# A change to a kernel

A Trainium2 kernel in raw Bass for eight cores. Each change is traced through the code before it is run; then its result is given, and at the end why.

## The inputs

From the reference program:

~~~python
kernel_name = 'mk_hybrid_d1_jaxref_1024_66d51c'
~~~

The reference program's inputs, by name, type and shape, before any split over the cores:

~~~text
L0_attn_a_x: float32 [16, 2048, 1024]
L0_attn_a_Wq: float32 [1024, 1024]
L0_attn_a_bq: float32 [1024]
L0_attn_a_Wk: float32 [1024, 1024]
L0_attn_a_bk: float32 [1024]
L0_attn_a_Wv: float32 [1024, 1024]
L0_attn_a_bv: float32 [1024]
L0_attn_a_Wo: float32 [1024, 1024]
L0_attn_a_bo: float32 [1024]
L0_attn_a_m: float32 [16]
L0_attn_b_time_decay: float32 [1024]
L0_attn_b_time_first: float32 [1024]
L0_attn_b_time_mix_k: float32 [1, 1, 1024]
L0_attn_b_time_mix_v: float32 [1, 1, 1024]
L0_attn_b_time_mix_r: float32 [1, 1, 1024]
L0_attn_b_W_key: float32 [1024, 1024]
L0_attn_b_W_value: float32 [1024, 1024]
L0_attn_b_W_receptance: float32 [1024, 1024]
L0_attn_b_W_output: float32 [1024, 1024]
L0_ffn_gate_w: float32 [16, 1024]
L0_ffn_w1: float32 [16, 1024, 512]
L0_ffn_w2: float32 [16, 512, 1024]
L0_ffn_w3: float32 [16, 1024, 512]
L0_ffn_ws1: float32 [1024, 1024]
L0_ffn_ws2: float32 [1024, 1024]
L0_ffn_ws3: float32 [1024, 1024]
~~~

## The kernel

This version passes the check below. Parts that the changes do not touch are left out, as marked.

~~~python
import numpy as np
from contextlib import ExitStack
import concourse.bass as bass
import concourse.mybir as mybir
from concourse.bass_utils import run_bass_kernel_spmd
F32 = mybir.dt.float32
BF16 = mybir.dt.bfloat16
U32 = mybir.dt.uint32
AF = mybir.ActivationFunctionType
OP = mybir.AluOpType
AX = mybir.AxisListType
D = 1024
NE = 16
# ... lines 14 to 17 left out
DM = D + 80
NSTREAM = 4
NA = 5
# ... lines 21 to 24 left out
KB = 1024
class Tick:
    def __init__(self, sem):
        self.sem = sem
# ... lines 29 to 33 left out
def build_nc(T=2048, NB=2):
    nc = bass.Bass("TRN2", target_bir_lowering=False)
    N = NB * T
    NT = N // 128
    NG = N // 512
    TB = T // 128
    GB = T // 512
    NM = (TOPK * N + NE * (TL - 1)) // TL
    NS = NM * TL
    LOGT = float(np.log(T))
    dram = lambda n, s, dt=F32, **kw: nc.dram_tensor(n, s, dt, **kw).ap()
    ext = lambda n, s, dt=F32: dram(n, s, dt, kind="ExternalInput")
    dx = ext("x", [N, D])
    dout = dram("out", [N, D], kind="ExternalOutput")
    dwq, dwk, dwv, dwo = (ext(n, [128, 8 * D]) for n in ("wq", "wk", "wv", "wo"))
    dwb = [ext(n, [128, 8 * D]) for n in ("wkey", "wval", "wrec", "wout")]
    dws = [ext(n, [128, 8 * D]) for n in ("ws1", "ws3", "ws2")]
    dwe = ext("we", [NE * 128, 12 * D])
    dgw = ext("gw", [128, 8 * NE])
    dpv = ext("pv", [128, 56])
    dbrep = ext("brep", [128, 3 * D])
    dcf = ext("cf", [128, TOK + NT])
    dcb = ext("cb", [128, 384], BF16)
    dselh = ext("selh", [16, D], BF16)
    dcv = ext("cvals", [128, 4])
    XN = [dram(f"xnorm{i}", [N, DM if i % 2 else D], BF16) for i in range(4)]
# ... lines 60 to 65 stand in the diff
    sem = lambda name: es.enter_context(nc.semaphore(name))
    sems = lambda name, k: [sem(f"{name}_{i}") for i in range(k)]
    base = 16 * KB + 128
    at = [base]
    def const(name, shape, dt=F32):
        size = int(np.prod(shape[1:])) * (2 if dt == BF16 else 4)
        t = nc.alloc_sbuf_tensor_at(name, shape, dt, offset=at[0])
        at[0] += -(-size // 32) * 32
# ... lines 74 to 78 left out
    gw = const("gw_s", [128, 8 * NE], BF16)
# ... lines 80 to 89 left out
    rm = const("rm", [128, 8, 80], BF16)
# ... lines 91 to 110 left out
    R1 = base + 17 * KB + 256
    assert at[0] <= R1, at[0]
    R2 = R1 + 64 * KB
    R4 = R2 + 64 * KB
    ZB = 8 * KB + 256
    END = 224 * KB
    def place(name, off, shape, dt=F32):
        size = int(np.prod(shape[1:])) * (2 if dt == BF16 else 4)
        assert off + size <= END, (name, off + size - END)
        return nc.alloc_sbuf_tensor_at(name, shape, dt, offset=off)
    def row(off, *items):
        out = []
        for name, k, shape, dt in items:
            size = -(-int(np.prod(shape[1:])) * (2 if dt == BF16 else 4) // 32) * 32
            out.append([place(f"{name}_{i}", off + i * size, shape, dt) for i in range(k)])
            off += k * size
        return out
    xT = [place(f"xT{g}", R1 + 8 * KB * g, [128, 8, 512], BF16) for g in range(NG)]
    wslot = [place(f"wslot{i}", R2 + 16 * KB * i, [128, 8 * D], BF16) for i in range(4)]
    wk, wv, wo, wq = wslot
    wp = [wv, wk]
    WS = [place(n, R2 + 16 * KB * i, [128, 8 * D], BF16)
          for n, i in (("ws1_s", 2), ("ws3_s", 1), ("ws2_s", 0))]
    ews = [place(f"ews{i}", at, [128, 12 * D], BF16)
           for i, at in enumerate((R2 + 48 * KB, R1, R1 + 32 * KB, R4 + ZB))]
    xTs = [place(f"xTs{i}", R1 + (24 + 32 * i) * KB, [128, 8, 512], BF16) for i in range(2)]
    wkey, wval, wrec, wout = (place(n, R2 + 16 * KB * i, [128, 8 * D], BF16)
                              for i, n in enumerate(("wkey_s", "wval_s", "wrec_s", "wout_s")))
    a_xt, a_xn, a_kb, a_sq, a_kn, a_v, (brep,), a_mt, (zero,) = row(
# ... lines 140 to 143 left out
        ("zero", 1, [128, DM], BF16))
    selh = place("selh", R4 + 60 * KB + 256, [16, D], BF16)
    q_b, q_x = row(R4, ("q_b", 2, [128, 8, 512], BF16), ("q_x", 4, [128, D], F32))
    q_sq, = row(R4 + 32 * KB, ("q_sq", 1, [128, 8, 512], BF16))
    (q_x4,), (q_r,), q_rb, q_xn = row(
        R4 + 48 * KB + 192, ("q_x4", 1, [128, D], F32), ("q_r", 1, [16, 512], F32),
        ("q_rb", 2, [16, 512], BF16), ("q_xn", 2, [128, D], BF16))
    q_x.append(q_x4)
    s_x, s_a, s_sil, s_src, (s_tmp,), (s_R,), (s_te,) = row(
        R4 + ZB, ("s_x", 3, [128, D], F32), ("s_a", 2, [128, 8, 512], BF16),
        ("s_silb", 4, [128, 512], BF16), ("s_src", 5, [128, DM], BF16),
        ("s_tmp", 1, [128, NT * 64], F32), ("s_R", 1, [128, NT * 16], F32),
        ("s_te", 1, [128, 160], F32))
    xsT, m_a, m_sil = row(R4 + ZB + 24 * KB, ("xsT", 6, [128, 8, TL], BF16),
                          ("m_a", 2, [128, 4, TL], BF16), ("m_sil", 4, [128, TL], BF16))
# ... lines 159 to 175 stand in the diff
    for i, v in enumerate([1e-5, LN2_10, CAP]):
        nc.const_aps.register(F32, v, cvals[:, i:i + 1])
# ... lines 178 to 184 stand in the diff
    s_sg = sem("s_sg")
    s_bar = {e: sem("s_bar_" + e) for e in ("pe", "act", "dve", "pool", "sp")}
    s_dve = sem("s_dve_own")
    s_act = sem("s_act_own")
    s_xnT = sems("s_xnT", NG)
    s_xt = sems("s_xt", 3)
    s_st = sem("s_lnstat")
    s_xn = sem("s_xn")
    s_xns = sems("s_xn_stored", 2)
# ... lines 194 to 203 left out
    s_wpd = sem("s_wp_dve")
    s_qps = sem("s_qps")
    s_qsq = sem("s_qsq")
    s_ssps = sem("s_ssps")
    s_ssm = sem("s_ssm")
    s_qr = sem("s_qr")
# ... lines 210 to 217 stand in the diff
    s_rE = sem("s_rE")
    s_asps = sem("s_assign_ps")
    s_asg = sem("s_assign")
    s_sw = sems("s_ws", 3)
    s_sh1 = sem("s_sh1")
    s_sh3 = sem("s_sh3")
    s_ssil = sem("s_ssil")
# ... lines 225 to 236 stand in the diff
    s_we = sems("s_we", NSTREAM)
    s_xsT = sems("s_xsT", 6)
    s_mh = sem("s_mh")
    s_msil = sem("s_msil")
    s_masl = sem("s_masl")
    s_yps = sem("s_yps")
# ... lines 243 to 249 stand in the diff
    s_sv = sem("s_saved")
    s_xg = sem("s_xg")
    s_xg0 = sem("s_xg0")
    s_mixd = sem("s_mixd")
    s_mix = sem("s_mix")
    s_kvr = sem("s_kvr")
# ... lines 256 to 274 left out
    s_cy = sems("s_cy", 4)
    s_cu = sem("s_cu")
    s_cz = sem("s_cz")
    def ln_b(j):
        return 2 * NT + j
    def ln_f(i):
        return 3 * NT + i
    NB4 = NG - NA
    late = [tuple(range(8 + 8 * k if k < 2 else 12 + 4 * k, 12 + 8 * k if k < 2 else 16 + 4 * k))
            for k in range(NB4)]
    is_late = [any(j in r for r in late) for j in range(NT)]
    tiles_c = []
    for j in range(NT):
        before = sum(is_late[:j])
        tiles_c.append(4 * NA + before if is_late[j] else j - before)
    def late_h(j):
        if j < 8:
            return (2 * j, 2 * j + 1)
# ... lines 293 to 303 stand in the diff
            if other != me:
                eng.wait_ge(s_bar[other], n)
    def order(n):
        run = -(-NM // NSTREAM)
        return n % NSTREAM * run + n // NSTREAM
    def loads(f, n):
        return f * len(range(n % NSTREAM, NM, NSTREAM)) + n // NSTREAM + 1
    def stored(eng, L):
        eng.wait_ge(s_xns[L % 2], 16 * (L // 2 + 1))
    def tensor_program(t):
        mm = t.matmul
        def attn_a_kv():
            t.wait_ge(s_wa["wk"], 16)
            for i in range(NT):
# ... lines 318 to 320 left out
                for kv, w in ((0, wk), (1, wv)):
                    J = 2 * i + kv
                    if J == 1:
                        t.wait_ge(s_wa["wv"], 16)
# ... lines 325 to 346 left out
        def fold_wo():
            t.wait_ge(s_wa["wo"], 16)
            for b in range(NB):
                t.wait_ge(s_mt, b + 1)
                for p in range(8):
# ... lines 352 to 357 left out
                    for n in range(2):
                        for h in range(2):
                            r = 64 * h
                            m = mm(ps[r:r + 64, (2 * (J % 3) + n) * 512:(2 * (J % 3) + n + 1) * 512],
                                   a_mt[b][r:r + 64, 64 * p:64 * p + 64],
                                   wo[r:r + 64, p * D + n * 512: p * D + (n + 1) * 512],
# ... lines 364 to 367 left out
        def q_mm(g):
            for p in range(8):
# ... lines 370 to 374 left out
                for kb in range(8):
                    m = mm(bank(Q % 2), wq[:, kb * D + p * 128: kb * D + (p + 1) * 128],
# ... lines 377 to 398 left out
                   start=True, stop=True).then_inc(s_bc, 1)
        def gate(g, xg, out, first):
            for c in range(4):
                for kb in range(8):
                    m = mm(out[:, c * 16:(c + 1) * 16], xg[:, kb, c * 128:(c + 1) * 128],
                           gw[:, kb * 16:(kb + 1) * 16], start=c == 0 and kb == 0, stop=kb == 7,
# ... lines 405 to 412 stand in the diff
                if O >= 2:
                    t.wait_ge(s_x1, O - 1)
                for n in range(2):
                    for kb in range(8):
                        m = mm(bank(4 + 2 * (O % 2) + n),
                               q_b[g % 2][:, kb, c * 128:(c + 1) * 128],
                               wp[g // GB][:, kb * D + n * 512: kb * D + (n + 1) * 512],
# ... lines 420 to 444 left out
        def shared(f, g0, g1):
            ws1, ws3, ws2 = WS
            def src(g):
                return xT[g] if g < NA else xTs[xq(g) % 2]
            def xq(g):
                return g - NA if f == 0 else g - NG + NB4
            def mm1(g):
                if g >= NA:
# ... lines 453 to 465 left out
            def mm2(g):
# ... lines 467 to 469 left out
                for c in range(4):
                    Z = 4 * g + c
                    if Z >= 2:
                        t.wait_ge(s_z, Z - 1)
                    if Z % NT == 1:
                        t.wait_ge(s_asg, 3 * f + 1)
                    for n in range(2):
                        for ib in range(8):
                            m = mm(bank(4 + 2 * (Z % 2) + n),
# ... lines 479 to 492 left out
        def experts(f):
            def mm1(i):
                t.wait_ge(s_xsT[i % 6], 16 * (i // 6 + 1))
                n = i % NM
                t.wait_ge(s_we[n % NSTREAM], 16 * loads(f, n))
                w, x = ews[n % NSTREAM], xsT[i % 6]
                for ib in range(4):
# ... lines 500 to 502 left out
                    for k in range(2):
                        for kb in range(8):
                            c0 = kb * D + k * 512 + ib * 128
                            m = mm(bank(H % 4)[:, k * TL:(k + 1) * TL], w[:, c0:c0 + 128],
# ... lines 507 to 509 left out
            def mm2(i):
                w = ews[i % NM % NSTREAM]
# ... lines 512 to 526 left out
        def attn_b():
            t.wait_ge(s_wb, 16 * 3)
            def kvr(g):
                for p in range(8):
# ... lines 531 to 535 left out
                        t.wait_ge(s_mix, 24 * g + 24)
                    for k, w in enumerate((wkey, wval, wrec)):
                        for kb in range(8):
                            m = mm(bank(3 * (J % 2) + k),
                                   w[:, kb * D + p * 128: kb * D + (p + 1) * 128],
                                   b_mix[k][:, kb, :], start=kb == 0, stop=kb == 7)
# ... lines 542 to 548 stand in the diff
                        O = 8 * g + 2 * c + n
                        if O >= 2:
                            t.wait_ge(s_x3, O - 1)
                        if n == 0 and c == 0 and g > 1:
                            t.wait_ge(s_rL, NG + g - 1)
                        for kb in range(8):
                            m = mm(bank(6 + n), b_y[g % 2][:, kb, c * 128:(c + 1) * 128],
                                   wout[:, kb * D + n * 512: kb * D + (n + 1) * 512],
                                   start=kb == 0, stop=kb == 7)
                        m.then_inc(s_bo, 1)
            def gate_b(g, last):
# ... lines 560 to 563 left out
                gate(g, xn4T, bank(6), g)
            for st in range(NG + 2):
                if st < NG:
                    kvr(st)
                if 1 <= st <= NG:
                    out(st - 1)
                if st >= 2:
                    gate_b(st - 2, min(st, NG))
# ... lines 572 to 575 left out
        shared(0, 0, NA)
# ... lines 577 to 579 left out
        shared(0, NA, NG)
# ... lines 581 to 583 left out
        shared(1, NG, NG + NA)
# ... lines 585 to 587 left out
        shared(1, NG + NA, 2 * NG)
        barrier(t, "pe", 8)
    def scalar_program(s):
        own = Tick(s_act)
        act = s.activation
        def norm(L, x, xn, dst):
            r = lnr[:, 4 * (L % 4):4 * (L % 4) + 4]
            v = mv[:, 4 * (L % 4):4 * (L % 4) + 4]
            s.wait_ge(s_st, L + 1)
            n = own.on(act(r[:, 0:1], v[:, 1:2], AF.Ln, bias=1e-5))
            s.wait_ge(s_act, n)
            n = own.on(act(r[:, 1:2], r[:, 0:1], AF.Exp, scale=-0.5))
            s.wait_ge(s_act, n)
            n = own.on(act(r[:, 2:3], v[:, 2:3], AF.Identity, scale=r[:, 1:2]))
            s.wait_ge(s_act, n)
            if L >= 2:
                stored(s, L - 2)
            act(xn[:, :], x[:, :], AF.Identity, scale=r[:, 1:2], bias=r[:, 2:3]).then_inc(s_xn, 1)
            s.wait_ge(s_xn, L + 1)
            s.dma_start(dst, xn[:, :]).then_inc(s_xns[L % 2], 16)
        def rows(i):
            return slice(i * 128, (i + 1) * 128)
# ... lines 610 to 615 left out
        def attn_a_kv():
            s.wait_ge(s_cv, 16)
            for i in range(8):
                norm(i, a_xt[i % 3], a_xn[i % 2], XN[0][rows(i), :])
            head_scales()
            for i in range(NT):
# ... lines 622 to 630 left out
                if i + 8 < NT:
                    norm(i + 8, a_xt[(i + 8) % 3], a_xn[i % 2], XN[0][rows(i + 8), :])
# ... lines 633 to 644 left out
        def attn_a_out():
# ... lines 646 to 663 left out
            for g in range(NG):
                if g + 1 < NG:
                    q(g + 1)
                for c in range(4):
                    O = 4 * g + c
                    norm(NT + O, q_x[O % 5], q_xn[O % 2], XN[1][rows(O), 0:D])
# ... lines 670 to 672 left out
        def softexp(R):
            s.wait_ge(s_rL, R + 1)
# ... lines 675 to 679 left out
            act(s_sil[H % 4][:, :], bank(2 * (H % 2)), AF.Silu).then_inc(s_ssil, 1)
        def shared(f, g0, g1):
            for H in range(8 * g0, 8 * g1):
                sil_s(H)
        def combine(f):
            for j in range(NT):
# ... lines 686 to 692 stand in the diff
                    H = 4 * i + ib
                    s.wait_ge(s_mh, H + 1)
                    if H >= 4:
                        s.wait_ge(s_masl, H - 3)
                    act(m_sil[ib][:, :], bank(H % 4)[:, 0:TL], AF.Silu).then_inc(s_msil, 1)
            sil(f * NM)
# ... lines 699 to 707 left out
        def attn_b():
            def restore_o(J):
                g, p = J // 8, J % 8
                if p == 0 and g % GB == 0:
                    s.wait_ge(s_st0, g // GB + 1)
# ... lines 713 to 716 left out
                act(b_O[J % 3][:, 0:1], b_st[:, p, 0:1], AF.Identity).then_inc(s_rO, 1)
            def restore_pq(J):
                if J >= 2:
                    s.wait_ge(s_den, J - 1)
                act(b_PQ[J % 2][:, :, 0], b_st[:, J % 8, 1:3], AF.Identity).then_inc(s_rPQ, 1)
            def save(J):
                s.wait_ge(s_sec, J + 1)
                act(b_st[:, J % 8, 0:1], b_O[J % 3][:, 512:513], AF.Identity)
                act(b_st[:, J % 8, 1:3], b_PQ[J % 2][:, :, 512], AF.Identity).then_inc(s_sv, 1)
            def wkv(g):
                for p in range(10):
                    J = 8 * g + p
                    if p < 8:
# ... lines 730 to 734 left out
                        b, aa, ee, er = b_b[J % 3], b_aa[J % 2], b_ee[J % 3], b_er[J % 2]
# ... lines 736 to 751 left out
                    if 1 <= p <= 8:
# ... lines 753 to 755 left out
                        act(b_den[K % 2][:, :], b_den[K % 2][:, :], AF.Ln).then_inc(s_lden, 1)
                    if p >= 2:
                        K = J - 2
                        s.wait_ge(s_lsum, K + 1)
                        act(b_den[K % 2][:, :], b_den[K % 2][:, :], AF.Exp,
                            scale=-1.0).then_inc(s_rec, 1)
# ... lines 762 to 768 stand in the diff
                if 1 <= st <= NG:
                    norm4(st - 1)
                if st >= 2:
                    softexp(NG + st - 2)
        attn_a_kv()
        fold_wo()
        attn_a_out()
        barrier(s, "act", 1)
        shared(0, 0, NA)
# ... lines 778 to 784 left out
        shared(1, NG, NG + NA)
# ... lines 786 to 790 left out
    def vector_program(v):
        own = Tick(s_dve)
        tt_, ts_, stt, red = v.tensor_tensor, v.tensor_scalar, v.scalar_tensor_tensor, v.tensor_reduce
# ... lines 794 to 796 left out
        def stats(L, x):
            st = bst[:, 12 * (L % 2):12 * (L % 2) + 12]
            m = mv[:, 4 * (L % 4):4 * (L % 4) + 4]
            v.bn_stats(st[:, 0:6], x[:, 0:512])
            chain(v.bn_stats(st[:, 6:12], x[:, 512:1024]))
            if L >= 4:
                v.wait_ge(s_xn, L - 3)
            chain(v.bn_aggr(m[:, 0:2], st))
            ts_(m[:, 2:3], m[:, 0:1], -1.0, 0.0, OP.mult, OP.add).then_inc(s_st, 1)
        def head_scales():
            v.wait_ge(s_const, 16 * 4)
            chain(v.tensor_copy(rm[:, :, 64:65], cf[:, PCOL:PCOL + 1]
# ... lines 809 to 815 left out
        def attn_a_kv():
# ... lines 817 to 828 left out
            chain(v.memset(rm[:, :, :], 0.0))
# ... lines 830 to 863 left out
        def attn_a_out():
# ... lines 865 to 876 left out
            def bias(O):
                x = q_x[O % 5]
                v.wait_ge(s_xa[O % 5], 16 * (O // 5 + 1))
# ... lines 880 to 903 left out
        def route(R, g, f, psum):
            v3 = lambda a, b: a.rearrange("p (t e) -> p t e", e=b)
            L, E, S = v3(rL[:, :], 16), v3(rE[:, :], 16), v3(rS[:, :], 16)
            lg = v3(psum[:, 0:64], 16)
            one = lambda a: a.rearrange("p (t o) -> p t o", o=1)
            v.wait_ge(s_gps, R + 1)
            chain(red(r4[:, 0:4], lg, AX.X, OP.max))
            tt_(L, lg, one(r4[:, 0:4]).broadcast_to((128, 4, 16)), OP.subtract).then_inc(s_rL, 1)
            v.wait_ge(s_rE, R + 1)
# ... lines 913 to 928 left out
            keep = rrk[:, :].rearrange("p (a o) -> p a o", o=1).broadcast_to((128, 16, 4))
            chain(tt_(rL[:, :].rearrange("p (a e) -> p a e", e=4),
                      rS[:, :].rearrange("p (a e) -> p a e", e=4), keep, OP.mult))
# ... lines 932 to 940 left out
            oh = OH[:, g * 256:(g + 1) * 256].rearrange("p (t j e) -> p t j e", t=4, j=4)
            ids = rid[:, :].rearrange("p (t j o) -> p t j o", t=4, o=1).broadcast_to((128, 4, 4, 16))
            io = cf[:, IOTA:IOTA + 16].rearrange("p (o k e) -> p o k e", o=1, k=1)
            chain(tt_(oh, ids, io.broadcast_to((128, 4, 4, 16)), OP.is_equal))
            mk = v3(MK[:, g * 64:(g + 1) * 64], 16)
            m2, m3 = v3(rGT[:, :], 16), v3(rEQ[:, :], 16)
# ... lines 947 to 954 stand in the diff
            chain(stt(m3, oh[:, :, 3, :], 3.0, m2, OP.mult, OP.add))
            tt_(row[:, :, 0:16], m3, one(cf[:, TOK + 4 * g:TOK + 4 * g + 4])
                .broadcast_to((128, 4, 16)), OP.add)
            chain(v.tensor_copy(row[:, :, 16:32], S))
            chain(tt_(S, S, row[:, :, 16:32], OP.subtract))
            chain(v.tensor_copy(row[:, :, 32:48], S))
            chain(tt_(S, S, row[:, :, 32:48], OP.subtract))
            v.tensor_copy(row[:, :, 48:64], S).then_inc(s_rm, 1)
# ... lines 963 to 971 left out
        def assign(f):
# ... lines 973 to 1002 left out
            chain(ts_(te, te, float(NE - 1), 0.0, OP.min, OP.add))
# ... lines 1004 to 1008 left out
            chain(v.memset(eq.rearrange("p (s k) -> p s k", s=NSTREAM)[:, :, 0:1], 0.0))
# ... lines 1010 to 1028 left out
        def shared(f, g0, g1):
            assign(f)
            for ib in range(8):
                asl_s(8 * g0 + ib)
            for g in range(g0, g1):
                if g + 1 < g1:
                    for ib in range(8):
# ... lines 1036 to 1053 stand in the diff
                if is_late[j]:
                    Z = f * NT + tiles_c[j]
                    v.wait_ge(s_zps, Z + 1)
                    tt_(x[:, :], x[:, :], bank(4 + 2 * (Z % 2), 2), OP.add).then_inc(s_z, 1)
                    v.wait_ge(s_z, Z + 1)
                v.wait_ge(s_cu, w + 1)
                tt_(x[:, :], x[:, :], y[:, 2 * D:3 * D], OP.add).then_inc(s_cz, 1)
                if f == 0:
                    v.wait_ge(s_cz, w + 1)
                    stats(ln_b(j), x)
# ... lines 1064 to 1100 left out
        def attn_b():
            def first(J):
                p = J % 8
                O, b, ee = b_O[J % 3], b_b[J % 3], b_ee[J % 3]
# ... lines 1105 to 1111 left out
                v.tensor_tensor_scan(O[:, 1:513], wdec[:, p:p + 1].broadcast_to((128, 512)), k,
                                     b_st[:, p, 0:1], OP.add, OP.max).then_inc(s_o, 1)
# ... lines 1114 to 1118 left out
            def second(J):
                p = J % 8
                PQ, b, aa, ee = b_PQ[J % 2], b_b[J % 3], b_aa[J % 2], b_ee[J % 3]
# ... lines 1122 to 1125 left out
                chain(tt_(b_bv[:, :], b[:, :], vv, OP.mult))
# ... lines 1127 to 1129 left out
                tt_(b_num[J % 3][:, :], ee[:, :], vv, OP.mult).then_inc(s_kvrf, 1)
# ... lines 1131 to 1133 left out
                v.tensor_tensor_scan(PQ[:, 0, 1:513], aa[:, :], b_bv[:, :], b_st[:, p, 1:2],
                                     OP.mult, OP.add)
                v.tensor_tensor_scan(PQ[:, 1, 1:513], aa[:, :], b[:, :], b_st[:, p, 2:3],
                                     OP.mult, OP.add).then_inc(s_sec, 1)
            def wkv(g):
                if g % GB == 0:
                    if g > 0:
                        v.wait_ge(s_sv, 8 * g)
                    v.memset(b_st[:, :, 0:1], -1e38)
                    v.memset(b_st[:, :, 1:3], 0.0).then_inc(s_st0, 1)
                    v.wait_ge(s_st0, g // GB + 1)
# ... lines 1145 to 1149 left out
            def mixes(g):
                if g > 0:
                    v.wait_ge(s_kvr, 24 * g)
                for p in range(8):
                    n = 8 * g + p
                    v.wait_ge(s_mixd, n + 1)
                    for k, tm in enumerate((TMK, TMV, TMR)):
                        stt(b_mix[k][:, p, :], b_d[n % 2][:, :], pv[:, tm + p:tm + p + 1],
                            XG[:, p, 15:527], OP.mult, OP.add).then_inc(s_mix, 1)
# ... lines 1159 to 1166 stand in the diff
                        tt_(x[:, n * 512:(n + 1) * 512], x[:, n * 512:(n + 1) * 512],
                            bank(6 + n), OP.add).then_inc(s_x3, 1)
                    v.wait_ge(s_x3, 2 * i + 2)
                    stats(ln_f(i), x)
            mixes(0)
            for st in range(NG + 2):
                if st < NG:
                    wkv(st)
                if 1 <= st <= NG:
                    x3(st - 1)
                if st + 1 < NG:
                    mixes(st + 1)
                if st >= 2:
                    route(NG + st - 2, st - 2, 1, bank(6))
# ... lines 1181 to 1184 left out
        shared(0, 0, NA)
# ... lines 1186 to 1192 left out
        shared(1, NG, NG + NA)
        barrier(v, "dve", 6)
        experts(1)
        barrier(v, "dve", 7)
        combine(1)
        barrier(v, "dve", 8)
    def gpsimd_program(g):
        r_ns, r_we, r_y = (g.alloc_register(n) for n in
                           ("last_sorted_row", "last_weight_row", "last_result"))
# ... lines 1202 to 1210 stand in the diff
            src = XN[1 + 2 * f]
            end = (f + 1) * NT
            def fetch(n):
                if n >= 5:
                    g.wait_ge(s_sc[n % 5], 64 * (n // 5))
                i = n % NT
# ... lines 1217 to 1221 left out
            for n in range(f * NT, end):
                if n + 2 < end:
                    fetch(n + 2)
                g.wait_ge(s_src_ld[n % 5], 16 * (n // 5 + 1))
                for j in range(4):
                    J = 4 * (n % NT) + j
# ... lines 1228 to 1233 stand in the diff
        def experts(f):
            for n in range(NM):
                i = f * NM + n
                for h in range(2):
                    g.wait_ge(s_y[h], i + 1)
                    g.indirect_dma_start(
                        Y, bass.IndirectOffsetOnAxis(yi[i % 4][:, h:h + 1], 0),
                        m_y[2 * h + i % 2][:, :], None, bounds_check=r_y,
# ... lines 1242 to 1248 stand in the diff
            g.memset(XG[:, :, 0:16], 0.0).then_inc(s_xg0, 1)
        def combine(f):
            if f == 0:
                clear()
            for j in range(NT):
                w = f * NT + j
                y = cy[w % 4]
# ... lines 1256 to 1258 left out
                if f == 0 and j == NT - 6:
                    g.wait_ge(s_zps, NT)
                    for w, d in ((wkey, dwb[0]), (wval, dwb[1]), (wrec, dwb[2])):
                        g.dma_start(w[:, :], d).then_inc(s_wb, 16)
        def attn_b():
            def steps(q):
                g.wait_ge(s_xg, 16 * (q + 1))
                for p in range(8):
# ... lines 1267 to 1269 left out
                    g.tensor_tensor(b_d[n % 2][:, :], XG[:, p, 16:528], XG[:, p, 15:527],
                                    OP.subtract).then_inc(s_mixd, 1)
            def wkv(q):
                for p in range(10):
                    J = 8 * q + p
                    if p < 8:
                        O = b_O[J % 3]
# ... lines 1277 to 1280 left out
                        g.tensor_tensor(b_aa[J % 2][:, :], O[:, 0:512], O[:, 1:513],
                                        OP.subtract).then_inc(s_aa, 1)
                    if p >= 2:
# ... lines 1284 to 1286 left out
                        g.tensor_tensor(b_den[K % 2][:, :], b_den[K % 2][:, :], b_er[K % 2][:, :],
                                        OP.add).then_inc(s_lsum, 1)
                    if 1 <= p <= 8:
                        K = J - 1
                        PQ = b_PQ[K % 2]
# ... lines 1292 to 1295 left out
                        g.tensor_tensor(b_num[K % 3][:, :], b_num[K % 3][:, :], PQ[:, 0, 0:512],
                                        OP.add)
                        g.tensor_tensor(b_den[K % 2][:, :], b_ee[K % 3][:, :], PQ[:, 1, 0:512],
                                        OP.add).then_inc(s_den, 1)
                    if p >= 2:
                        K = J - 2
                        g.wait_ge(s_rec, K + 1)
                        if K >= 16:
# ... lines 1304 to 1310 stand in the diff
                    g.wait_ge(s_mix, 24 * (st + 1))
                    clear()
# ... lines 1313 to 1321 stand in the diff
        g.dma_start(wq[:, :], dwq).then_inc(s_wa["wq"], 16)
# ... lines 1323 to 1342 stand in the diff
        barrier(g, "pool", 4)
        attn_b()
        g.wait_ge(s_kvr, 24 * NG)
        for k in range(3):
            g.dma_start(WS[k][:, :], dws[k]).then_inc(s_sw[k], 16)
# ... lines 1348 to 1359 stand in the diff
        barrier(g, "pool", 8)
    def sync_program(sp):
        rows = lambda i: slice(i * 128, (i + 1) * 128)
        zdone = [0]
        def zfill(k):
            while zdone[0] < min(k, NM):
                z = zdone[0]
                for h in range(2):
# ... lines 1368 to 1377 stand in the diff
                    stored(sp, 4 * g + c)
                sp.dma_start_transpose(xT[g][:, :, :],
                                       XN[0][g * 512:(g + 1) * 512, :]).then_inc(s_xnT[g], 16)
            for i in range(3, NT):
                if i >= 3:
                    sp.wait_ge(s_xn, i - 2)
                sp.dma_start(a_xt[i % 3][:, :], dx[rows(i), :]).then_inc(s_xt[i % 3], 16)
# ... lines 1385 to 1393 left out
        def attn_a_out():
            sp.wait_ge(s_mt, NB)
            def load(i):
                if i >= 5:
                    sp.wait_ge(s_xas[i % 5], 16 * (i // 5))
                    sp.wait_ge(s_xn, NT + i - 4)
                sp.dma_start(q_x[i % 5][:, :], dx[rows(i), :]).then_inc(s_xa[i % 5], 16)
            for i in range(4):
                load(i)
            for i in range(NT):
                sp.wait_ge(s_x1, i + 1)
                sp.dma_start(XR[0][rows(i), :], q_x[i % 5][:, :]).then_inc(s_xas[i % 5], 16)
                if i + 4 < NT:
                    load(i + 4)
                zfill(NT - 8 + (NM - NT + 8) * (i + 1) // NT)
                if i % 4 == 3:
                    g = i // 4
                    for c in range(4):
# ... lines 1412 to 1425 stand in the diff
                sp.wait_ge(s_sh3, 8 * (xts(q - 2) + 1))
            sp.dma_start_transpose(xTs[q % 2][:, :, :],
                                   XN[1 + 2 * (g // NG)][g % NG * 512:(g % NG + 1) * 512, 0:D]
# ... lines 1429 to 1464 stand in the diff
                    sp.wait_ge(s_cz, w - 3)
                sp.dma_start(cy[w % 4][:, :].rearrange("p (k d) -> p k d", d=D),
                             Yt[tiles_c[j]]).then_inc(s_cy[w % 4], 16)
            turn(q0)
            for j in range(2):
# ... lines 1470 to 1483 stand in the diff
                    turn(q0 + 2)
                if f == 0 and j == 10:
                    for i in range(4):
# ... lines 1487 to 1494 stand in the diff
        def experts(f):
            def meta(n):
                i = f * NM + n
                r0 = order(n) * TL
                if i >= 4:
                    sp.wait_ge(s_sel, i - 3)
                sp.dma_start(xm[i % 4][:, :, :],
                             XS[r0:r0 + TL, D:DM].rearrange("(h p) m -> p h m", p=128)
# ... lines 1503 to 1518 left out
        def attn_b():
            def tiles(g):
                sp.wait_ge(s_mix, 24 * g)
                if g % GB == 0:
                    sp.wait_ge(s_xg0, g // GB + 1)
                    sp.dma_start_transpose(XG[:, :, 16:528],
                                           XN[2][g * 512:(g + 1) * 512, :]).then_inc(s_xg, 16)
                else:
                    sp.dma_start_transpose(XG[:, :, :],
                                           XN[2][g * 512 - 16:(g + 1) * 512, :]).then_inc(s_xg, 16)
# ... lines 1529 to 1542 stand in the diff
                    sp.wait_ge(s_gps, NG + g)
                sp.dma_start_transpose(xn4T[:, :, :],
# ... lines 1545 to 1562 stand in the diff
        for d, src in ((pv, dpv), (cf, dcf), (cb, dcb), (selh, dselh)):
            sp.dma_start(d[:, :], src).then_inc(s_const, 16)
        attn_a_kv()
        attn_a_out()
        barrier(sp, "sp", 1)
        shared(0, 0, NA)
# ... lines 1569 to 1575 left out
        shared(1, NG, NG + NA)
# ... lines 1577 to 1592 left out
def host_pack(inp, T, N, NM):
# ... lines 1594 to 1596 left out
    m = dict(wq=_pk(f32("attn_a_Wq")), wk=_pk(f32("attn_a_Wk")), wv=_pk(f32("attn_a_Wv")),
             wo=_pk(f32("attn_a_Wo")), wkey=_pk(f32("attn_b_W_key").T),
             wval=_pk(f32("attn_b_W_value").T), wrec=_pk(f32("attn_b_W_receptance").T),
             wout=_pk(f32("attn_b_W_output").T), ws1=_pk(f32("ffn_ws1")),
             ws3=_pk(f32("ffn_ws3")), ws2=_pk(f32("ffn_ws2")), gw=_pk(f32("ffn_gate_w").T))
    w1, w2, w3 = f32("ffn_w1"), f32("ffn_w2"), f32("ffn_w3")
    m["we"] = np.concatenate([np.concatenate(
        [_pk(np.concatenate([w1[e], w3[e]], axis=1)), _pk(w2[e])], axis=1) for e in range(NE)])
# ... lines 1605 to 1614 left out
    NT = N // 128
# ... lines 1616 to 1631 left out
    m.update(cf=cf, cb=cb.astype(bf), cvals=cv, selh=selh.astype(bf))
    return m
def kernel(**inp):
    x = np.asarray(inp["L0_attn_a_x"], dtype=np.float32)
    B, T = x.shape[:2]
    NB = B // 8
    m = host_pack(inp, T, NB * T, (TOPK * NB * T + NE * (TL - 1)) // TL)
# ... lines 1639 to 1649 left out
~~~

## The check

Each version is built for the chip and then run in the instruction-level simulator with its race detector on. The run must end, and the outputs must be finite and agree with the reference within bounds. A version can fail by a data race, a semaphore race, a deadlock, NaN or inf, wrong values, a read of memory that it has not written, or a refusal by the build. The simulator fills memory that was never written with NaN and refuses most reads of bytes that still belong to an earlier tile.

## Change 1, to the kernel above

~~~diff
--- before.py
+++ after.py
@@ -60,6 +60,7 @@
     XR = [dram(f"xres{i}", [N, D]) for i in range(2)]
     XZ = dram("xffn", [N, D])
     X2 = dram("xmid", [N, D])
+    WE = dram("we16", [NE * 128, 12 * D], BF16)
     XS = dram("xsort", [NS, DM], BF16)
     Y = dram("ytok", [TOPK * N, D])
     es = ExitStack()
@@ -159,17 +160,18 @@
     m_y = [place(f"m_y_{i}", R1 + (24, 28, 56, 60)[i] * KB, [128, D], F32) for i in range(4)]
     cy = [place(f"c_y_{i}", at, [128, 4 * D], F32)
           for i, at in enumerate((R1, R1 + 32 * KB, R2 + 48 * KB, R4 + ZB + 32 * KB))]
+    s_x += [place(f"s_x_{i}", R1 + (8 + 4 * i) * KB, [128, D], F32) for i in (3, 4)]
     c_xn = [place(f"c_xn_{i}", R4 + ZB + (48 + 2 * i) * KB, [128, D], BF16) for i in range(2)]
-    b_mix, b_y, b_x2, b_xn, b_num = row(
+    b_mix, b_y, b_x2, b_num = row(
         R1, ("b_mix", 3, [128, 8, 512], BF16), ("b_y", 2, [128, 8, 512], BF16),
-        ("b_x2", 3, [128, D], F32), ("b_xn", 2, [128, D], BF16), ("b_num", 3, [128, 512], F32))
-    (XG,), (xn4T,), b_O, b_PQ, b_d, b_b, b_aa, b_ee, (b_bv,), b_er, b_den, (b_st,) = row(
+        ("b_x2", 4, [128, D], F32), ("b_num", 3, [128, 512], F32))
+    (XG,), (xn4T,), b_O, b_PQ, b_d, b_b, b_aa, b_ee, (b_bv,), b_er, b_den, (b_st,), b_xn = row(
         R4, ("XG", 1, [128, 8, 528], BF16), ("xn4T", 1, [128, 8, 512], BF16),
         ("b_O", 3, [128, 520], F32), ("b_PQ", 2, [128, 2, 520], F32),
         ("b_d", 2, [128, 512], BF16), ("b_b", 3, [128, 512], F32),
         ("b_aa", 2, [128, 512], F32), ("b_ee", 3, [128, 512], F32), ("b_bv", 1, [128, 512], F32),
         ("b_er", 2, [128, 512], F32), ("b_den", 2, [128, 512], F32),
-        ("b_st", 1, [128, 8, 4], F32))
+        ("b_st", 1, [128, 8, 4], F32), ("b_xn", 2, [128, D], BF16))
     ps = es.enter_context(nc.psum_tensor("ps", [128, 8 * 512], F32))
     def bank(i, n=1):
         return ps[:, i * 512:(i + n) * 512]
@@ -178,7 +180,6 @@
     s_const = sem("s_const")
     s_cv = sem("s_cvals")
     s_brep = sem("s_brep")
-    s_gw = sem("s_gw")
     s_wa = {n: sem("s_load_" + n) for n in ("wk", "wv", "wo", "wq")}
     s_zero = sem("s_zero")
     s_zfill = sem("s_zfill")
@@ -210,8 +211,8 @@
     s_qn = sem("s_qn")
     s_bc = sem("s_bc")
     s_ops = sem("s_ops")
-    s_xa = sems("s_xa", 5)
-    s_xas = sems("s_xa_stored", 5)
+    s_xa = sems("s_tile_loaded", 5)
+    s_xas = sems("s_tile_stored", 5)
     s_x1 = sem("s_x1")
     s_gps = sem("s_gps")
     s_rL = sem("s_rL")
@@ -225,12 +226,11 @@
     s_sasl = sem("s_sasl")
     s_zps = sem("s_zps")
     s_z = sem("s_z")
-    s_sx = sems("s_sx", 3)
-    s_sxs = sems("s_sx_stored", 3)
     s_src_ld = sems("s_src", 5)
     s_sc = sems("s_scat", 5)
     s_rm = sem("s_rowmeta")
-    s_rms = sems("s_rowmeta_stored", 2)
+    s_rmp = sems("s_rowmeta_a", 2)
+    s_rms = sems("s_rowmeta_b", 2)
     s_xm = sems("s_xm", 4)
     s_sel = sem("s_sel")
     s_pad = sem("s_pad")
@@ -243,7 +243,7 @@
     s_y = sems("s_y", 2)
     s_yst = sems("s_y_stored", 2)
     s_wb = sem("s_wb")
-    s_wo = sem("s_wout")
+    s_wc = sem("s_copied")
     s_st0 = sem("s_state0")
     s_rO = sem("s_restored_o")
     s_rPQ = sem("s_restored_pq")
@@ -293,11 +293,27 @@
         if 12 <= j < 16:
             return (2 * j - 8, 2 * j - 7)
         return ()
-    UA = 4 * NA + NT
+    CR, BR = 5, 4
     def xts(q):
         return NA + q if q < NB4 else NG + q - NB4
-    def rows_a(k):
-        return len(range(k, NT, 5))
+    USES = (("a", NT, 5), ("s0", 4 * NA, 3), ("c0", NT, CR), ("b", NT, BR), ("s1", 4 * NA, 3), ("c1", NT, CR))
+    RING = {name: size for name, count, size in USES}
+    def ring(stage, i):
+        k, n = i % RING[stage], 0
+        for name, count, size in USES:
+            if name == stage:
+                return k, n + i // size
+            if k < size:
+                n += len(range(k, count, size))
+    def emptied(eng, stage):
+        total = [0] * 5
+        for name, count, size in USES:
+            for k in range(size):
+                total[k] += len(range(k, count, size))
+            if name == stage:
+                break
+        for k in range(RING[stage]):
+            eng.wait_ge(s_xas[k], 16 * total[k])
     def barrier(eng, me, n):
         eng.drain().then_inc(s_bar[me], 1)
         for other in ("pe", "act", "dve", "pool", "sp"):
@@ -405,8 +421,7 @@
                            skip_group_check=True)
             m.then_inc(s_gps, 1)
         def attn_a_out():
-            t.wait_ge(s_wa["wq"], 16)
-            t.wait_ge(s_gw, 16)
+            t.wait_ge(s_wa["wq"], 32)
             t.wait_ge(s_const, 16 * 4)
             def out(g, c):
                 O = 4 * g + c
@@ -542,7 +557,7 @@
                         m.then_inc(s_kvr, 1)
             def out(g):
                 if g == 0:
-                    t.wait_ge(s_wo, 16)
+                    t.wait_ge(s_wa["wo"], 32)
                 t.wait_ge(s_yw, 8 * g + 8)
                 for c in range(4):
                     for n in range(2):
@@ -686,7 +701,7 @@
                 for h in late_h(j):
                     sil_s(8 * (f * NG + NA) + h)
                 if f == 0:
-                    norm(ln_b(j), s_x[(4 * NA + j) % 3], c_xn[j % 2], XN[2][rows(tiles_c[j]), :])
+                    norm(ln_b(j), s_x[j % CR], c_xn[j % 2], XN[2][rows(tiles_c[j]), :])
         def experts(f):
             def sil(i):
                 for ib in range(4):
@@ -762,7 +777,7 @@
             def norm4(g):
                 for c in range(4):
                     i = 4 * g + c
-                    norm(ln_f(i), b_x2[i % 3], b_xn[i % 2], XN[3][rows(i), 0:D])
+                    norm(ln_f(i), b_x2[i % BR], b_xn[i % 2], XN[3][rows(i), 0:D])
             for st in range(NG + 2):
                 if st < NG:
                     wkv(st)
@@ -947,8 +962,8 @@
             tt_(m2, oh[:, :, 0, :], oh[:, :, 1, :], OP.add)
             chain(tt_(m3, oh[:, :, 2, :], oh[:, :, 3, :], OP.add))
             chain(tt_(mk, m2, m3, OP.add))
-            if R >= 2:
-                v.wait_ge(s_rms[R % 2], 16 * (R // 2))
+            if g >= 2:
+                v.wait_ge((s_rms if f else s_rmp)[g % 2], 16 * (g // 2))
             row = rm[:, 4 * (R % 2):4 * (R % 2) + 4, :]
             chain(tt_(S, S, mk, OP.mult))
             chain(stt(m2, oh[:, :, 2, :], 2.0, oh[:, :, 1, :], OP.mult, OP.add))
@@ -1036,18 +1051,18 @@
                         asl_s(8 * (g + 1) + ib)
                 for c in range(4):
                     Z = 4 * g + c
-                    u = f * UA + Z - f * NT
-                    v.wait_ge(s_sx[u % 3], 16 * (u // 3 + 1))
+                    k, n = ring(f"s{f}", Z - f * NT)
+                    v.wait_ge(s_xa[k], 16 * (n + 1))
                     v.wait_ge(s_zps, Z + 1)
-                    tt_(s_x[u % 3][:, :], s_x[u % 3][:, :], bank(4 + 2 * (Z % 2), 2),
+                    tt_(s_x[k][:, :], s_x[k][:, :], bank(4 + 2 * (Z % 2), 2),
                         OP.add).then_inc(s_z, 1)
         def combine(f):
             for j in range(NT):
                 for h in late_h(j):
                     asl_s(8 * (f * NG + NA) + h)
-                u, w = f * UA + 4 * NA + j, f * NT + j
-                x, y = s_x[u % 3], cy[w % 4]
-                v.wait_ge(s_sx[u % 3], 16 * (u // 3 + 1))
+                (k, n), w = ring(f"c{f}", j), f * NT + j
+                x, y = s_x[k], cy[w % 4]
+                v.wait_ge(s_xa[k], 16 * (n + 1))
                 v.wait_ge(s_cy[w % 4], 16 * (w // 4 + 1))
                 chain(tt_(x[:, :], x[:, :], y[:, 0:D], OP.add))
                 chain(tt_(x[:, :], x[:, :], y[:, D:2 * D], OP.add))
@@ -1159,8 +1174,9 @@
             def x3(g):
                 for c in range(4):
                     i = 4 * g + c
-                    x = b_x2[i % 3]
-                    v.wait_ge(s_xa[i % 3], 16 * (rows_a(i % 3) + i // 3 + 1))
+                    k, m = ring("b", i)
+                    x = b_x2[k]
+                    v.wait_ge(s_xa[k], 16 * (m + 1))
                     for n in range(2):
                         O = 2 * i + n
                         v.wait_ge(s_bo, O + 1)
@@ -1202,9 +1218,9 @@
         g.reg_mov(r_ns, NS - 1)
         g.reg_mov(r_we, NE * 128 - 1)
         g.reg_mov(r_y, TOPK * N - 1)
-        def load_expert(n):
+        def load_expert(f, n):
             t = order(n)
-            g.indirect_dma_start(ews[n % NSTREAM][:, :], None, dwe,
+            g.indirect_dma_start(ews[n % NSTREAM][:, :], None, WE if f else dwe,
                                  bass.IndirectOffsetOnAxis(li[:, t:t + 1], 0), bounds_check=r_we,
                                  oob_is_err=False).then_inc(s_we[n % NSTREAM], 16)
         def scatter(f):
@@ -1228,6 +1244,10 @@
                     g.indirect_dma_start(
                         XS, bass.IndirectOffsetOnAxis(pos[:, J:J + 1], 0), s_src[n % 5][:, :], None,
                         bounds_check=r_ns, oob_is_err=False).then_inc(s_sc[n % 5], 16)
+        def carry(q):
+            g.wait_ge(s_rm, q + 1)
+            g.dma_start(XN[1][q * 512:(q + 1) * 512, D:DM].rearrange("(c p) m -> p c m", p=128),
+                        rm[:, 4 * (q % 2):4 * (q % 2) + 4, :]).then_inc(s_rmp[q % 2], 16)
         def scattered(f):
             for k in range(5):
                 g.wait_ge(s_sc[k], 64 * len(range(k, (f + 1) * NT, 5)))
@@ -1242,7 +1262,7 @@
                         oob_is_err=False).then_inc(s_yst[i % 2], 16)
                 if n + NSTREAM < NM:
                     g.wait_ge(s_yps, 2 * i + 2)
-                    load_expert(n + NSTREAM)
+                    load_expert(f, n + NSTREAM)
             for k in range(2):
                 g.wait_ge(s_yst[k], 32 * len(range(k, (f + 1) * NM, 2)))
         def clear():
@@ -1304,7 +1324,11 @@
                             g.wait_ge(s_bo, 8 * (q - 1))
                         g.tensor_tensor(b_y[q % 2][:, K % 8, :], b_num[K % 3][:, :],
                                         b_den[K % 2][:, :], OP.mult).then_inc(s_yw, 1)
-            g.dma_start(wout[:, :], dwb[3]).then_inc(s_wo, 16)
+            def copy(st):
+                for e in range(NE * st // NG, NE * (st + 1) // NG):
+                    r = slice(e * 128, (e + 1) * 128)
+                    g.dma_start(WE[r, :], dwe[r, :]).then_inc(s_wc, 16)
+            g.dma_start(wout[:, :], dwb[3]).then_inc(s_wa["wo"], 16)
             steps(0)
             for st in range(NG):
                 if st + 1 < NG and (st + 1) % GB == 0:
@@ -1313,9 +1337,10 @@
                 wkv(st)
                 if st + 1 < NG:
                     steps(st + 1)
+                copy(st)
         g.dma_start(wk[:, :], dwk).then_inc(s_wa["wk"], 16)
         g.dma_start(wv[:, :], dwv).then_inc(s_wa["wv"], 16)
-        g.dma_start(gw[:, :], dgw).then_inc(s_gw, 16)
+        g.dma_start(gw[:, :], dgw).then_inc(s_wa["wq"], 16)
         g.wait_ge(s_kvps, 8)
         g.dma_start(wo[:, :], dwo).then_inc(s_wa["wo"], 16)
         g.wait_ge(s_kvps, 16)
@@ -1323,20 +1348,26 @@
         g.wait_ge(s_wpa, 4 * NB)
         g.wait_ge(s_wpd, 4 * NB)
         g.dma_start(WS[0][:, :], dws[0]).then_inc(s_sw[0], 16)
+        for q in range(GB - 1):
+            carry(q)
         g.wait_ge(s_ops, 4 * GB)
         g.dma_start(WS[1][:, :], dws[1]).then_inc(s_sw[1], 16)
+        for q in range(GB - 1, NG):
+            carry(q)
+        for k in range(2):
+            g.wait_ge(s_rmp[k], 16 * (NG // 2))
         barrier(g, "pool", 1)
         g.dma_start(WS[2][:, :], dws[2]).then_inc(s_sw[2], 16)
         scatter(0)
         g.wait_ge(s_asg, 3)
-        load_expert(0)
+        load_expert(0, 0)
         g.wait_ge(s_sh3, 8 * 3)
-        load_expert(1)
+        load_expert(0, 1)
         g.wait_ge(s_sh3, 8 * NA)
-        load_expert(2)
+        load_expert(0, 2)
         scattered(0)
         barrier(g, "pool", 2)
-        load_expert(3)
+        load_expert(0, 3)
         experts(0)
         barrier(g, "pool", 3)
         combine(0)
@@ -1348,12 +1379,13 @@
         barrier(g, "pool", 5)
         scatter(1)
         g.wait_ge(s_asg, 6)
-        load_expert(0)
-        load_expert(1)
-        load_expert(2)
+        g.wait_ge(s_wc, 16 * NE)
+        load_expert(1, 0)
+        load_expert(1, 1)
+        load_expert(1, 2)
         scattered(1)
         barrier(g, "pool", 6)
-        load_expert(3)
+        load_expert(1, 3)
         experts(1)
         barrier(g, "pool", 7)
         combine(1)
@@ -1368,10 +1400,10 @@
                     sp.dma_start(XS[z * TL + h * 128:z * TL + (h + 1) * 128, :],
                                  zero[:, :]).then_inc(s_zfill, 16)
                 zdone[0] += 1
-        def carry(R, g, f):
-            sp.wait_ge(s_rm, R + 1)
-            sp.dma_start(XN[1 + 2 * f][g * 512:(g + 1) * 512, D:DM].rearrange("(c p) m -> p c m", p=128),
-                         rm[:, 4 * (R % 2):4 * (R % 2) + 4, :]).then_inc(s_rms[R % 2], 16)
+        def carry(g):
+            sp.wait_ge(s_rm, NG + g + 1)
+            sp.dma_start(XN[3][g * 512:(g + 1) * 512, D:DM].rearrange("(c p) m -> p c m", p=128),
+                         rm[:, 4 * (g % 2):4 * (g % 2) + 4, :]).then_inc(s_rms[g % 2], 16)
         def attn_a_kv():
             def turn(g):
                 for c in range(4):
@@ -1412,14 +1444,8 @@
                         stored(sp, NT + 4 * g + c)
                     sp.dma_start_transpose(xT[g][:, :, :],
                                            XN[1][g * 512:(g + 1) * 512, 0:D]).then_inc(s_xnT[g], 16)
-                if i % 4 == 1 and i > 4:
-                    carry(i // 4 - 1, i // 4 - 1, 0)
-            carry(NG - 1, NG - 1, 0)
-            for k in range(5):
-                sp.wait_ge(s_xas[k], 16 * len(range(k, NT, 5)))
+            emptied(sp, "a")
             sp.wait_ge(s_zfill, 32 * NM)
-            for k in range(2):
-                sp.wait_ge(s_rms[k], 16 * (NG // 2))
         def turn(q):
             g = xts(q)
             if q >= 2:
@@ -1429,36 +1455,36 @@
                                    ).then_inc(s_xnT[q % 2], 16)
         def shared(f, g0, g1):
             def load(z):
-                u = f * UA + z
-                if u >= 3:
-                    sp.wait_ge(s_sxs[u % 3], 16 * (u // 3))
-                sp.dma_start(s_x[u % 3][:, :], XR[f][rows(z), :]).then_inc(s_sx[u % 3], 16)
+                k, n = ring(f"s{f}", z)
+                if z >= 3:
+                    sp.wait_ge(s_xas[k], 16 * n)
+                sp.dma_start(s_x[k][:, :], XR[f][rows(z), :]).then_inc(s_xa[k], 16)
             if f == 1:
                 turn(NB4)
                 turn(NB4 + 1)
             load(0)
             load(1)
             for z in range(4 * NA):
-                u = f * UA + z
+                k, n = ring(f"s{f}", z)
                 sp.wait_ge(s_z, f * NT + z + 1)
-                sp.dma_start(XZ[rows(z), :], s_x[u % 3][:, :]).then_inc(s_sxs[u % 3], 16)
+                sp.dma_start(XZ[rows(z), :], s_x[k][:, :]).then_inc(s_xas[k], 16)
                 if z + 2 < 4 * NA:
                     load(z + 2)
                 if f == 1 and z % 4 == 1 and z // 4 + 2 < NA:
                     turn(NB4 + z // 4 + 2)
-            for k in range(3):
-                sp.wait_ge(s_sxs[k], 16 * len(range(k, f * UA + 4 * NA, 3)))
+            emptied(sp, f"s{f}")
         def combine(f):
             Yt = Y.rearrange("(c k p) d -> c p k d", p=128, k=TOPK)
             dst = X2 if f == 0 else dout
             q0 = f * NG
             def xload(j):
-                u = f * UA + 4 * NA + j
-                sp.wait_ge(s_sxs[u % 3], 16 * (u // 3))
-                if f == 0 and j >= 3:
-                    sp.wait_ge(s_xn, ln_b(j - 3) + 1)
-                sp.dma_start(s_x[u % 3][:, :], (XR[f] if is_late[j] else XZ)[rows(tiles_c[j]), :]
-                             ).then_inc(s_sx[u % 3], 16)
+                k, n = ring(f"c{f}", j)
+                if j >= CR:
+                    sp.wait_ge(s_xas[k], 16 * n)
+                if f == 0 and j >= CR:
+                    sp.wait_ge(s_xn, ln_b(j - CR) + 1)
+                sp.dma_start(s_x[k][:, :], (XR[f] if is_late[j] else XZ)[rows(tiles_c[j]), :]
+                             ).then_inc(s_xa[k], 16)
             def yload(j):
                 w = f * NT + j
                 if w >= 4:
@@ -1470,14 +1496,15 @@
                 xload(j)
                 yload(j)
             turn(q0 + 1)
+            xload(2)
             yload(2)
             yload(3)
             for j in range(NT):
-                u = f * UA + 4 * NA + j
+                k, n = ring(f"c{f}", j)
                 sp.wait_ge(s_cz, f * NT + j + 1)
-                sp.dma_start(dst[rows(tiles_c[j]), :], s_x[u % 3][:, :]).then_inc(s_sxs[u % 3], 16)
-                if j + 2 < NT:
-                    xload(j + 2)
+                sp.dma_start(dst[rows(tiles_c[j]), :], s_x[k][:, :]).then_inc(s_xas[k], 16)
+                if j + 3 < NT:
+                    xload(j + 3)
                 if j + 4 < NT:
                     yload(j + 4)
                 if j == 7:
@@ -1487,8 +1514,7 @@
                         stored(sp, ln_b(i))
                     sp.wait_ge(s_xg0, 1)
                     sp.dma_start_transpose(XG[:, :, 16:528], XN[2][0:512, :]).then_inc(s_xg, 16)
-            for k in range(3):
-                sp.wait_ge(s_sxs[k], 16 * len(range(k, (f + 1) * UA, 3)))
+            emptied(sp, f"c{f}")
             if f == 0:
                 stored(sp, ln_b(NT - 2))
                 stored(sp, ln_b(NT - 1))
@@ -1529,14 +1555,13 @@
             def back(g):
                 for c in range(4):
                     i = 4 * g + c
-                    if i >= 3:
-                        sp.wait_ge(s_xas[i % 3], 16 * (rows_a(i % 3) + i // 3))
-                        sp.wait_ge(s_xn, ln_f(i - 3) + 1)
-                    sp.dma_start(b_x2[i % 3][:, :], X2[rows(i), :]).then_inc(s_xa[i % 3], 16)
-                    if c > 1:
-                        keep(i - 2)
-                keep(4 * g + 2)
-                keep(4 * g + 3)
+                    k, n = ring("b", i)
+                    if i >= BR:
+                        sp.wait_ge(s_xas[k], 16 * n)
+                        sp.wait_ge(s_xn, ln_f(i - BR) + 1)
+                    sp.dma_start(b_x2[k][:, :], X2[rows(i), :]).then_inc(s_xa[k], 16)
+                for c in range(4):
+                    keep(4 * g + c)
                 for c in range(4):
                     stored(sp, ln_f(4 * g + c))
                 if g > 0:
@@ -1545,18 +1570,17 @@
                                        XN[3][g * 512:(g + 1) * 512, 0:D]).then_inc(s_x4T, 16)
             def keep(i):
                 sp.wait_ge(s_x3, 2 * i + 2)
-                sp.dma_start(XR[1][rows(i), :], b_x2[i % 3][:, :]).then_inc(s_xas[i % 3], 16)
+                sp.dma_start(XR[1][rows(i), :], b_x2[i % BR][:, :]).then_inc(s_xas[ring("b", i)[0]], 16)
             for st in range(NG + 2):
                 if st + 1 < NG:
                     tiles(st + 1)
                 if 1 <= st <= NG:
                     back(st - 1)
                 if st >= 2:
-                    carry(NG + st - 2, st - 2, 1)
-            for k in range(3):
-                sp.wait_ge(s_xas[k], 16 * (rows_a(k) + len(range(k, NT, 3))))
+                    carry(st - 2)
+            emptied(sp, "b")
             for k in range(2):
-                sp.wait_ge(s_rms[k], 16 * NG)
+                sp.wait_ge(s_rms[k], 16 * (NG // 2))
         sp.dma_start(cvals[:, :], dcv).then_inc(s_cv, 16)
         for i in range(3):
             sp.dma_start(a_xt[i][:, :], dx[rows(i), :]).then_inc(s_xt[i], 16)
~~~

### Trace

1. The diff, hunk by hunk.
- A DRAM tensor `WE` in BF16.
- `s_x` gains slots 3 and 4 in R1.
- `b_x2` goes to 4 slots; `b_xn` moves from R1 to the end of the R4 row.
- `s_gw` becomes a second use of `s_wa["wq"]`, and `s_wo` one of `s_wa["wo"]`.
- `s_sx`/`s_sxs` go; `s_xa`/`s_xas` count all tile rings through `ring` and `emptied`.
- Row metadata gets `s_rmp` (pass 0, Pool) and `s_rms` (pass 1, SP); `carry` splits accordingly.
- `WE` is filled by `copy(st)` on Pool, counted by `s_wc`, and read by `load_expert(1, n)`.
- Combine uses 5 slots and loads three tiles ahead. `back` loads four tiles, then keeps four.

2. Space. N = 4096, NT = 32, NG = 8, GB = 4, NB4 = 3. R1 = 33 KiB + 384, R2 = R1 + 64 KiB, R4 = 161 KiB + 384, so R4 has 64128 bytes before END. The attn_b row is XG 8448, xn4T 8192, b_O 6240, b_PQ 8320, b_d 2048, b_b 6144, b_aa 4096, b_ee 6144, b_bv 2048, b_er 4096, b_den 4096, b_st 128: 60000 bytes. With `b_xn` 4096 it is 64096, which fits by 32 bytes. In R1: 24576 + 16384 + 16384 + 6144 = 63488, within 64 KiB, so `b_num` keeps its offset.

3. Does the moved `b_xn` (R4+60000 to R4+64096) meet live bytes? `c_xn[1]` covers R4+59648 to R4+61696. Its stores are drained by `stored(sp, ln_b(NT - 1))` and its neighbour before SP leaves combine(0), and barrier 4 stands ahead of Pool's `attn_b()`. On the way out, `back` waits `stored(sp, ln_f(4 * g + c))` for every tile. Both sides are ordered.

4. Shared weight semaphores. `gw` and `wq` each add 16, and PE waits `s_wa["wq"], 32`. That is the full total, so mixed partial counts from two DMAs cannot satisfy it early. For wo, `fold_wo` waits 16; the second increment comes only in attn_b, and PE waits 32 there. The first DMA was complete long before, so 32 means wout landed.

5. Ring counts. For "a", `ring` gives n = i // 5, matching the vector's `i // 5 + 1`. Per-slot totals after "a" are 7, 7, 6, 6, 6; s0 adds 7, 7, 6 to slots 0 to 2. So s0's tile 0 waits for load 8 on slot 0, and `emptied` for s0 asks 14, 14, 12 completions on slots 0 to 2. c0 slot 4 at j = 4 has n = 6, and its vector wait is 16 × 7: the seventh load of that semaphore. Counts agree. For j ≥ 5, `xload` waits for the store of j − 5 and its `s_xn`. For "b", load i ≥ 4 waits keep i − 4 and its norm, both earlier. No cycle shows there.

6. Metadata carry. Pass 0: Pool's `carry(q)` adds 16 to `s_rmp[q % 2]`; route at g ≥ 2 waits 16 × (g // 2), so g = 2 waits for carry 0, g = 7 for three carries of slot 1. Pool drains 16 × 4 on both before barrier 1, so the metadata columns of XN[1] are complete for scatter. Pool does carries 0 to 2 before waiting `s_ops` for 16; those carries need only routes 0 to 2, which do not need WS[1]. Pass 1 mirrors this on SP, with 16 × 4 at the end.

7. `WE`. `copy` covers two experts per stage, 16 in all. The source is F32 and the destination BF16, a casting DMA, and it is issued from gpsimd; the Trainium skill's DMA page ties casts to SWDGE, so the engine is right. The reader waits `s_wc, 16 * NE`, the total of every copy, before any `load_expert(1, ...)`. Closed.

8. New `s_x` slots: offset `R1 + (8 + 4 * i) * KB` for i in (3, 4). Slot 3 is R1+20K to R1+24K; slot 4 is R1+24K to R1+28K. Neighbours used in combine: `cy[0]` R1 to R1+16K, `cy[1]` R1+32K to R1+48K. Slot 3 meets neither. `xTs` sits at `R1 + (24 + 32 * i) * KB` and each is 8 × 512 × 2 = 8 KiB, so `xTs[0]` is R1+24K to R1+32K. Slot 4 covers the lower half of `xTs[0]`, that is kb 0 to 3 of every partition. Is `xTs[0]` live while slot 4 is in use?

9. Who uses `xTs[0]` in combine(0). SP calls `turn(q0)` with q = 0, filling `xTs[0]` with group 5. PE runs `shared(0, NA, NG)`, where `src(5)` is `xTs[0]`. Its half-blocks are evacuated by the scalar and vector programs inside their combine loops: `late_h(j)` for j < 8 returns (2j, 2j+1). So group 5's h = 0 to 7 spread over j = 0 to 3. The matmuls read all eight kb slices of the source, the overlapped ones among them.

10. When slot 4 is written. SP loads tiles 0, 1, 2 up front. At j = 1 it waits `s_cz` for 2, stores tile 1, then calls `xload(4)`. Since 4 < CR, no wait is taken: nothing concerning `xTs[0]`, `s_sh1` or `s_sh3`. At `s_cz` = 2 the vector has finished late_h(0) and late_h(1), that is h 0 to 3. Blocks h 4 and 5 are only handled at j = 2, and h 6 and 7 at j = 3, both after that point. `sil_s` evacuates `bank(2 * (H % 2))`, a two-deep bank rotation, so h 6 needs h 4 evacuated first. PE's exact waits in `mm1` are left out, but no wait on PE's side can order SP's DMA after PE's reads, since SP waits only on `s_cz`.

11. Could some other edge order the pair? A PE read before the write would need SP to wait on PE or on something after h 7; its waits up to there are `s_cz` 2 and the waits before the earlier loads. A write before the read would mean wrong operands, with PE having no wait on `s_xa[4]`. So XR/XZ float bytes land under matmuls of group 5.

12. Later trips. At j = 7, `turn(q0 + 2)` puts group 7 into `xTs[0]`; tile 9 is loaded into slot 4 at j = 6, so the transpose write and the tile load share bytes as well. Tile 14 goes in at j = 11, just before group 7's blocks at j = 12 to 15. combine(1) repeats it, xq(13) = 8 being even. The fault is not a one-off at an edge.

13. Weighing. Rings, carries, the BF16 expert copy and the tight 32-byte fit hold. The overlap of slot 4 and `xTs[0]` is present on every schedule, first met in combine(0) with tile 4. Wrong values or NaN would follow, but the race detector should name the unordered DMA write against TensorE's reads first. Because the placements are fixed addresses made by `alloc_sbuf_tensor_at`, the build's space assert does not see it. The forecast is a failure by data race.

Verdict before the run: it fails with a data race (chance of passing: 4 in 100).

### Result

The version failed with a data race.

~~~text
RaceCondition: Single-core race (core 0)
WRITE(s_x_4_183) without proper synchronization with prior op READ(xTs0_108) which is PE instruction #10380, but this WRITE is only synchronized with PE instructions through #10355. The current op is SDMA packets on HWDGE queue of SP (qSPDynamicHW) engines 0,1,2,3,4,5,6,7,8,9,10,11,12,13,14,15 (#487 on engine 0).
Prior Instruction I-11813 :  PE Matmult out=[dt.float32@ps_set+1536:[[4096, 128], [1, 512]]] in=[dt.bfloat16@xTs0_108_set:[[4096, 128], [1, 512]], dt.bfloat16@ws3_s_102_set+640:[[8192, 128], [1, 128]]] start_tensor_calc=True stop_tensor_calc=False tile_size=(128, 128) tile_position=(0, 0) 
Current Instruction I-43409 :  SP DMACopy out=[dt.float32@s_x_4_183_set:[[1024, 128], [1, 1024]]] in=[dt.float32@xffn_set+524288:[[1024, 128], [1, 1024]]] queue=qSPDynamicHW mode=Copy oob_is_err=True cce_op=AluOpType.bypass single_packet=False ant_dge_precooked=True  update:S[s_tile_loaded_4]+=16
~~~

## Trying a fix

Steps 8 to 11 found this. The WRITE to `s_x_4` loads row 512 of `xffn`, tile 4; the READ of `xTs0` is the `ws3_s` matmul at +640, half-block 5, into bank 3. Slot 4 must leave R1+24K; R1+16K to R1+24K lies between `cy[0]` and `xTs[0]`.

~~~diff
--- before.py
+++ after.py
@@ -161,5 +161,5 @@
     cy = [place(f"c_y_{i}", at, [128, 4 * D], F32)
           for i, at in enumerate((R1, R1 + 32 * KB, R2 + 48 * KB, R4 + ZB + 32 * KB))]
-    s_x += [place(f"s_x_{i}", R1 + (8 + 4 * i) * KB, [128, D], F32) for i in (3, 4)]
+    s_x += [place(f"s_x_{i}", R1 + (4 + 4 * i) * KB, [128, D], F32) for i in (3, 4)]
     c_xn = [place(f"c_xn_{i}", R4 + ZB + (48 + 2 * i) * KB, [128, D], BF16) for i in range(2)]
     b_mix, b_y, b_x2, b_num = row(
~~~

Slot 3 becomes R1+16K to R1+20K and slot 4 R1+20K to R1+24K, ending where `xTs[0]` begins and starting after `cy[0]`. `ews[1]` and `xT[2]` also own those bytes, but the experts end at a barrier before combine and `b_mix` follows the next one. The ring counts stay as they are. The remaining risk is a second fault in the `WE` copy, the moved `b_xn` or a left-out line; on the printed code each looks ordered, so a pass is likely. Chance of passing: 90 in 100.

The patched version passed the check.

The run confirms that moving both slots clears the race and that no second fault stood behind it in the simulator; the patched version was not run on a chip. The patch cures the fault: the slots no longer share bytes with `xTs[0]`. It adds no wait and gives up no part of the change. R1+48 KiB to R1+56 KiB is another place that the printed placements leave free in combine.

## Why change 1 failed

The deciding rule is that two buffers placed on the same bytes need an order, such as by a wait, an explicit drain, a barrier or a chain of waits, that puts each new write behind the last use of the old contents. SP's first loads into the added slots take none, and `s_cz` at 2 shows how far Vector has come, and PE only through half-block 3, for which Vector had waited. Before the change, combine kept its tiles in three `s_x` slots from R4 + `ZB` on, which share no byte with `xTs`, so no such wait was needed.

A chip could be harmed too: the skill pages describe the engines and DMA as unsynchronized without semaphores, so float tile bytes can replace bf16 operands still to be read. Not run.

The trace in hindsight. The forecast was right, and steps 8 to 10 decided it. The 60000 and 64096 byte sums, the ring totals 14, 14, 12 and the h assignments recount correctly. In step 12 "tile" means the combine position j; by `tiles_c`, positions 9 and 14 hold row tiles 21 and 10.

Steps 9 and 10 leaned on left-out `mm1` lines for PE's reads; the message shows such a read. The later collisions in step 12 follow from the printed code, but no run shows them; the patched version lacks them, since its slots end at R1+24 KiB. Its pass is also consistent, in the simulator, with the ring counts, the carries, the casting copy and the 32-byte fit, though it tested none of them alone.

To carry over. When buffers are added at hand-written offsets in a reused region, list the byte range of every buffer live in that phase. For each overlap, find what orders the new write behind the last use of the old contents, such as a wait, an explicit drain, a barrier or a chain of waits, and do the same for the old buffer's next write; a ring's first loads may carry no wait, as here.
